# A change to a kernel

A Trainium2 kernel in raw Bass. Each change is traced through the code before it is run; then its result is given, and at the end why.

## The inputs

From the reference program:

~~~python
kernel_name = 'mk_macaron_d1_jaxref_r4_7f045b'
~~~

The reference program's inputs, by name, type and shape:

~~~text
L0_attn_hidden: float32 [8, 1024, 256]
L0_attn_Wk: float32 [64, 256]
L0_attn_Wv: float32 [64, 256]
L0_attn_Wq: float32 [64, 256]
L0_attn_Wo: float32 [256, 64]
L0_attn_ckw: float32 [64, 4]
L0_attn_ckb: float32 [64]
L0_attn_cvw: float32 [64, 4]
L0_attn_cvb: float32 [64]
L0_attn_cqw: float32 [64, 4]
L0_attn_cqb: float32 [64]
L0_attn_mW1: float32 [64, 64]
L0_attn_mW2: float32 [64, 64]
L0_attn_aW: float32 [64, 256]
L0_attn_ab: float32 [64]
L0_attn_eW: float32 [64, 256]
L0_attn_eb: float32 [64]
L0_attn_tW: float32 [64, 256]
L0_attn_tb: float32 [64]
L0_attn_norm_g: float32 [256]
L0_attn_gW: float32 [256, 256]
L0_attn_gb: float32 [256]
L0_ffn_gate_w: float32 [256, 8]
L0_ffn_w1: float32 [8, 256, 1024]
L0_ffn_w2: float32 [8, 1024, 256]
~~~

## The kernel

This version passes the check below. Parts that the changes do not touch are left out, as marked.

~~~python
from contextlib import ExitStack
import concourse.bass as bass
from concourse import mybir
F32 = mybir.dt.float32
F32R = mybir.dt.float32r
BF16 = mybir.dt.bfloat16
I32 = mybir.dt.int32
ALU = mybir.AluOpType
ACT = mybir.ActivationFunctionType
AX = mybir.AxisListType
P = 128
B, S, H = 8, 1024, 256
D = 64
CH = 128
NCH = S // CH
TOK = B * S
NT = TOK // P
KH = H // P
E, F, CAP = 8, 1024, 320
SLOTS = E * CAP
# ... lines 21 to 26 stand in the diff
BIG = 16384.0
TAPS = 4
BW = B * CH
class Semaphores(dict):
    def __init__(self, nc, ctx, prefix):
        self.nc, self.ctx, self.prefix = nc, ctx, prefix
    def __missing__(self, name):
        self[name] = self.ctx.enter_context(self.nc.semaphore(self.prefix + name))
        return self[name]
def bc(ap, shape):
    return ap.broadcast_to(shape)
def route(nc, sems, ctx, ps, t, name, weights):
    def sem(n):
        return sems[n]
    def sb(n, shape, dt):
        return ctx.enter_context(nc.sbuf_tensor(f"{name}_{n}", shape, dt))
    logits, ones_row = t["logits"], t["ones_row"]
    top = sb("top", [P, NT], F32)
    hit = sb("hit", [P, NT, E], F32)
    rank = sb("rank", [P, NT], F32)
    onehot = sb("onehot", [P, NT, E], BF16)
    total = sb("total", [P, NT, E], F32)
    running = sb("running", [P, NT, E], F32)
    place = sb("place", [P, NT, E], F32)
    pos = sb("pos", [P, NT], F32)
    over = sb("over", [P, NT], F32)
    slot = sb("slot", [P, NT], F32)
    slot_i = sb("slot_i", [P, NT], I32)
    row_i = sb("row_i", [P, NT], I32)
    col_i = sb("col_i", [P, NT], I32)
    row = sb("row", [P, NT], F32)
    col = sb("col", [P, NT], F32)
    row_hot = sb("row_hot", [P, NT, P], BF16)
    col_hot = sb("col_hot", [P, NT, 3, ST], BF16)
    found = sb("found", [P, 3, ST], F32)
    token = sb("token", [P, ST], F32)
    empty = sb("empty", [P, ST], F32)
    sc_f = sb("sc_f", [P, ST], F32)
    cum_ps = ps[:, 0, :].rearrange("p (n e) -> p n e", e=E)
    tot_ps = ps[:, 1, :].rearrange("p (n e) -> p n e", e=E)
    tab_ps = ps[:, 2, 0:3 * ST]
# ... lines 68 to 74 left out
    with nc.Block() as block:
        @block.sync
        def _(sp):
            for u in Weights.UNITS:
                weights.load(sp, 0, u)
        @block.vector
        def _(dve):
            v = nc.vector
            v.tensor_reduce(top[:], logits[:], AX.X, ALU.max).then_inc(chain, 1)
            dve.wait_ge(chain, 1)
            v.tensor_tensor(hit[:], logits[:], bc(top[:].unsqueeze(2), [P, NT, E]), ALU.is_equal).then_inc(chain, 1)
            dve.wait_ge(chain, 2)
            v.tensor_tensor(hit[:], hit[:], bc(t["rank_of_expert"][:].unsqueeze(1), [P, NT, E]),
# ... lines 88 to 91 left out
            v.tensor_tensor(onehot[:], hit[:], bc(rank[:].unsqueeze(2), [P, NT, E]),
# ... lines 93 to 96 left out
            for e in range(E):
# ... lines 98 to 101 left out
            v.tensor_tensor(running[:], running[:], total[:], ALU.subtract).then_inc(chain, 1)
# ... lines 103 to 110 left out
            v.tensor_scalar(slot[:], rank[:], -float(CAP), float(E * CAP) - 1.0, ALU.mult, ALU.add).then_inc(chain, 1)
# ... lines 112 to 129 left out
            for i in range(4):
                n = slice(i * QUARTER, (i + 1) * QUARTER)
# ... lines 132 to 144 left out
        def _(pe):
            pe.wait_ge(onehot_ready, 1)
            nc.tensor.matmul(ps[:, 0, :], t["upper"][:], onehot[:].rearrange("p n e -> p (n e)"), start=True, stop=True)
            nc.tensor.matmul(ps[:, 1, :], t["ones_bf"][:], onehot[:].rearrange("p n e -> p (n e)"), start=True,
# ... lines 149 to 152 left out
                    pe.wait_ge(row_hot_ready, n // QUARTER + 1)
                last = nc.tensor.matmul(tab_ps, row_hot[:, n, :], col_hot[:, n, :, :].rearrange("p a s -> p (a s)"),
                                        start=(n == 0), stop=(n == NT - 1))
            last.then_inc(table_ready, 1)
class Weights:
    UNITS = ("up", 0), ("up", 1), ("down", 0), ("down", 1)
    def __init__(self, nc, ctx, sems, t, name):
        def sb(n, unit, dt):
            shape = [P, KH, F] if unit[0] == "up" else [P, KF, H]
            return ctx.enter_context(nc.sbuf_tensor(f"{name}_{n}_{unit[0]}{unit[1]}", shape, dt))
        self.nc, self.t = nc, t
        self.raw = {u: sb("raw", u, F32) for u in self.UNITS}
        self.high = {u: sb("high", u, F32R) for u in self.UNITS}
        self.low = {u: sb("low", u, F32R) for u in self.UNITS}
        self.loaded = {u: sems[f"loaded_{u[0]}{u[1]}"] for u in self.UNITS}
        self.high_done = {u: sems[f"high_done_{u[0]}{u[1]}"] for u in self.UNITS}
        self.low_done = {u: sems[f"low_done_{u[0]}{u[1]}"] for u in self.UNITS}
    def load(self, sp, g, u):
        dram = self.t["w1" if u[0] == "up" else "w2"]
        sp.dma_start(self.raw[u][:], dram[bass.ds(g * 2 + u[1], 1), :, :].rearrange("o (k p) n -> p (o k) n", p=P)
                     ).then_inc(self.loaded[u], 16)
    def piece(self, w, u, f):
        return w[u][:, :, f * P:(f + 1) * P] if u[0] == "up" else w[u][:, f:f + 1, :]
def experts(nc, sems, ctx, ps, t, name, weights, rows_dram, result_dram, result_ready=None):
    def sem(n):
        return sems[n]
    def sb(n, shape, dt=F32):
        return ctx.enter_context(nc.sbuf_tensor(f"{name}_{n}", shape, dt))
    UP, DOWN = Weights.UNITS[0:2], Weights.UNITS[2:4]
    rows = sb("rows", [P, ST, H])
    stats = sb("stats", [P, PT, 6])
    moments = sb("moments", [P, PT, 2])
    rstd = sb("rstd", [P, PT])
    var_eps = sb("var_eps", [P, PT])
    spare = sb("spare", [P, 1])
    normed = sb("normed", [P, PT, H])
    normedT = sb("normedT", [P, KH, PT * P])
    normedT_high, normedT_low = sb("normedT_high", [P, KH, PT * P], F32R), sb("normedT_low", [P, KH, PT * P], F32R)
    lg = sb("lg", [P, PT, E])
# ... lines 192 to 198 stand in the diff
    stats_done = sem("stats_done")
    moments_done = sem("moments_done")
    rstd_done = sem("rstd_done")
    var_done = sem("var_done")
    normed_ready = sem("normed_ready")
    turned = sem("turned")
    turned_copied = sem("turned_copied")
    turned_split = sem("turned_split")
    logits_done = sem("logits_done")
    lg_copied = sem("lg_copied")
    lmax_done = sem("lmax_done")
    lg_shifted = sem("lg_shifted")
# ... lines 211 to 217 stand in the diff
    relu_split = sem("relu_split")
    y_done = [sem(f"y_done{i}") for i in range(2)]
    y_read = sem("y_read")
    padded = sem("padded")
    scattered = sem("pool_dma_scattered_" + name)
    YS = [[(0, 0, P, 0), (1, 0, P, P), (2, 0, D, 2 * P)], [(2, D, D, 0), (3, 0, P, P), (4, 0, P, 2 * P)]]
    NY = len(YS[0])
# ... lines 225 to 230 stand in the diff
                    weights.load(sp, g, u)
        @block.gpsimd
        def _(pool):
            def gather(g):
                for j in range(g * PT, (g + 1) * PT):
                    nc.gpsimd.indirect_dma_start(rows[:, j, :], None, rows_dram,
                                                 bass.IndirectOffsetOnAxis(t["gather_index"][:, j:j + 1], 0),
                                                 bounds_check=TOK - 1, oob_is_err=False).then_inc(gathered, 16)
            def power(g):
                pool.wait_ge(var_done, g + 1)
                nc.gpsimd.tensor_tensor(rstd[:], var_eps[:], t["minus_half"][:, 0:PT], ALU.pow).then_inc(rstd_done, 1)
            def scatter(g):
                for i in range(PT):
                    j = g * PT + i
                    pool.wait_ge(y_read, 2 * NY * g + (i + 1 if i < 2 else i + 2))
                    nc.gpsimd.indirect_dma_start(result_dram,
                                                 bass.IndirectOffsetOnAxis(t["scatter_index"][:, j:j + 1], 0),
                                                 rows[:, j, :], None,
# ... lines 249 to 255 stand in the diff
                pool.wait_ge(result_ready, 16)
            for g in range(PAIRS):
                if g + 1 < PAIRS:
                    power(g + 1)
                scatter(g)
            pool.wait_ge(scattered, 16 * ST)
        @block.vector
        def _(dve):
            v = nc.vector
            def norm(g):
                dve.wait_ge(gathered, 16 * PT * (g + 1))
                for i in range(PT):
                    v.bn_stats(stats[:, i, :], rows[:, bass.ds(g * PT + i, 1), :].rearrange("p o h -> p (o h)")
                               ).then_inc(stats_done, 1)
                dve.wait_ge(stats_done, PT * (g + 1))
                v.memset(spare[:], 0.0)
                for i in range(PT):
                    v.bn_aggr(moments[:, i, :], stats[:, i, :]).then_inc(moments_done, 1)
                dve.wait_ge(moments_done, PT * (g + 1))
# ... lines 275 to 293 stand in the diff
                v.tensor_reduce(lmax[:], lg[:], AX.X, ALU.max).then_inc(lmax_done, 1)
# ... lines 295 to 309 stand in the diff
                v.tensor_tensor(weights.piece(weights.low, u, f), weights.piece(weights.raw, u, f),
                                weights.piece(weights.high, u, f).bitcast(F32),
                                ALU.subtract).then_inc(weights.low_done[u], 1)
            def low_hidden(g, i, f):
                dve.wait_ge(relu_done, 2 * KF * g + KF * i + f + 1)
                v.scalar_tensor_tensor(hidden_low[i][:, f, i * D:], ps[:, 2 + (KF * i + f) % 3, 0:CAP], 0.0,
                                       hidden_high[i][:, f, i * D:].bitcast(F32), ALU.max,
                                       ALU.subtract).then_inc(relu_split, 1)
            def finish(g, i, j):
                tile, p0, n, _ = YS[i][j]
                dve.wait_ge(y_done[i], NY * g + j + 1)
                r = rows[p0:p0 + n, bass.ds(g * PT + tile, 1), :].rearrange("p o h -> p (o h)")
                v.scalar_tensor_tensor(r, ps[p0:p0 + n, 6 + (NY * i + j) % 2, 0:H],
# ... lines 323 to 331 stand in the diff
                    if not last:
# ... lines 333 to 364 stand in the diff
            pair(PAIRS - 1, False, True)
        @block.scalar
        def _(act):
            s = nc.scalar
            def high_piece(g, u, f, first):
                if f == 0:
                    act.wait_ge(weights.loaded[u], 16 * g + 16)
                if not first:
                    if u[0] == "up":
                        act.wait_ge(up_done[u[1]], KF * (g - 1) + f + 1)
                    elif f == 0:
# ... lines 376 to 389 stand in the diff
                if f == 0 and not first:
                    act.wait_ge(y_done[i], NY * g)
                act.wait_ge(up_done[i], KF * g + f + 1)
                s.activation(hidden_high[i][:, f, i * D:], ps[:, 2 + (KF * i + f) % 3, 0:CAP],
                             ACT.Relu).then_inc(relu_done, 1)
# ... lines 395 to 400 stand in the diff
                    if not last:
                        high_piece(g + 1, UP[0], f, False)
# ... lines 403 to 415 stand in the diff
            pair(PAIRS - 1, False, True)
        @block.tensor
        def _(pe):
            mm = nc.tensor.matmul
            def passes(dst, high_l, low_l, high_r, low_r, start, stop):
# ... lines 421 to 448 stand in the diff
                        pe.wait_ge(relu_split, 2 * KF * g + KF * i + f - 2)
                    for k in range(KH):
                        m, n = slice(f * P, (f + 1) * P), slice(i * CAP, (i + 1) * CAP)
                        last = passes(ps[:, 2 + (KF * i + f) % 3, 0:CAP], weights.high[UP[i]][:, k, m],
# ... lines 453 to 480 stand in the diff
            pair(PAIRS - 1, False, True)
def first_logits(nc, sems, ctx, ps, t, x_dram, xT_dram, x1_dram):
    def sem(n):
        return sems[n]
    GROUP = 1024
    PER = GROUP // P
    xt = [ctx.enter_context(nc.sbuf_tensor(f"xt{i}", [P, KH, GROUP], F32)) for i in range(2)]
    mean = ctx.enter_context(nc.sbuf_tensor("gate_mean", [P, E], F32))
    stage = ctx.enter_context(nc.sbuf_tensor("stage", [P, 2, P], F32))
    consts = sem("consts")
    x_copied = sem("x_copied")
    loaded = [sem(f"loaded{i}") for i in range(2)]
    mean_done = sem("mean_done")
    mean_copied = sem("mean_copied")
    centred = sem("centred")
    made = sem("made")
    read = sem("read")
    cast = sem("cast")
    loads = [(t["ident"][:], t["d_ident"]), (t["iota"][:], t["d_iota"]), (t["partition"][:], t["d_partition"]),
             (t["rank_of_expert"][:], t["d_rank"]), (t["gate_w"][:], t["d_gate_w"].rearrange("(k p) e -> p k e", p=P)),
             (stage[:, 0, :], t["d_upper"]), (t["mean_w"][:], t["d_mean_w"]), (stage[:, 1, :], t["d_ones"])]
    with nc.Block() as block:
        @block.sync
        def _(sp):
            def load(n, i):
                sp.dma_start(xt[i][:], xT_dram[:, bass.ds(n * GROUP, GROUP)].rearrange("(k p) n -> p k n", p=P)
                             ).then_inc(loaded[i], 16)
            for dst, src in loads:
                sp.dma_start(dst, src).then_inc(consts, 16)
            load(0, 0)
            load(1, 1)
            with sp.Fori(1, TOK // GROUP // 2) as n:
                for i in range(2):
                    sp.wait_ge(made, n * 2 + i - 1)
                    load(n * 2 + i, i)
        @block.gpsimd
        def _(pool):
            pool.dma_start(x1_dram.rearrange("(a b) h -> a (b h)", a=P), x_dram.rearrange("(a b) h -> a (b h)", a=P)
                           ).then_inc(x_copied, 16)
            pool.wait_ge(x_copied, 16)
        @block.vector
        def _(dve):
# ... lines 523 to 529 left out
            v.tensor_copy(mean[:], ps[:, 2, 0:E]).then_inc(mean_copied, 1)
            dve.wait_ge(mean_copied, 1)
            v.tensor_tensor(t["gate_c"][:], t["gate_w"][:], bc(mean[:].unsqueeze(1), [P, KH, E]),
                            ALU.subtract).then_inc(centred, 1)
            with dve.Fori(0, TOK // GROUP // 2) as n:
                for i in range(2):
                    dve.wait_ge(made, n * 2 + i + 1)
                    v.tensor_copy(t["logits"][:, bass.ds(n * (2 * PER) + i * PER, PER), :],
                                  ps[:, i, 0:PER * E].rearrange("p (n e) -> p n e", e=E)).then_inc(read, 1)
        @block.tensor
        def _(pe):
            pe.wait_ge(consts, 16 * len(loads))
            for k in range(KH):
                last = nc.tensor.matmul(ps[:, 2, 0:E], t["mean_w"][:], t["gate_w"][:, k, :], start=(k == 0),
                                        stop=(k == KH - 1))
            last.then_inc(mean_done, 1)
            pe.wait_ge(centred, 1)
            def group(n, i, first):
# ... lines 548 to 550 left out
                for j in range(PER):
                    for k in range(KH):
                        last = nc.tensor.matmul(ps[:, i, j * E:(j + 1) * E], xt[i][:, k, j * P:(j + 1) * P],
                                                t["gate_c"][:, k, :], start=(k == 0), stop=(k == KH - 1))
# ... lines 555 to 560 left out
def memory_attention(nc, sems, ctx, ps, t, x_dram, out_dram, d):
    def sem(n):
        return sems[n]
    def sb(n, shape, dt=F32):
        return ctx.enter_context(nc.sbuf_tensor(f"att_{n}", shape, dt))
# ... lines 566 to 569 left out
    w_kv, w_qq, w_ae = sb("w_kv", [P, KH, P]), sb("w_qq", [P, KH, P]), sb("w_ae", [P, KH, P])
    w_gt = sb("w_gt", [P, KH, H + D])
    w_o = sb("w_o", [D, H])
    conv_kv, conv_q = sb("conv_kv", [P, TAPS + 1]), sb("conv_q", [P, TAPS + 1])
    b_ae, b_t, b_g, norm_g = sb("b_ae", [P, 1]), sb("b_t", [P, D]), sb("b_g", [P, H]), sb("norm_g", [P, H])
    mean_a, mean_e = sb("mean_a", [P, P]), sb("mean_e", [P, P])
    fold, fold_low = sb("fold", [P, D]), sb("fold_low", [P, D])
    x_norm = sb("x_norm", [P, B, H])
    stats, moments, var_eps, rstd = sb("stats", [P, B, 6]), sb("moments", [P, B, 2]), sb("var_eps", [P, B]), sb("rstd", [P, B])
    xT = sb("xT", [P, KH, BW])
# ... lines 580 to 594 left out
    GATE, ENDS = two("GATE", [P, B, H]), two("ENDS", [P, B, 2])
    THETA, KNORM = two("THETA", [P, B]), two("KNORM", [P, B])
    x_res = sb("x_res", [P, B, H])
# ... lines 598 to 607 left out
    o_sq = squares[:].rearrange("p a b n -> p (a b n)")[:, 0:HALF * H].rearrange("p (b n) -> p b n", n=H)
    o_sum, o_mean, o_rs = sb("o_sum", [P, B]), sb("o_mean", [P, B]), sb("o_rs", [P, B])
    x2T = sb("x2T", [P, KH, BW])
# ... lines 611 to 631 left out
        sem(n) for n in ("state_made", "state_copied", "state_turned", "w2_copied", "gram_made", "gram_copied"))
    o_made, o_squared, o_meaned, o_rs_ready, gated_ready = (sem(n) for n in ("o_made", "o_squared", "o_meaned", "o_rs_ready", "gated_ready"))
    res_loaded, x2_ready, x2_stored, x2_turned, x2_turned_copied = (
        sem(n) for n in ("res_loaded", "x2_ready", "x2_stored", "x2_turned", "x2_turned_copied"))
# ... lines 636 to 649 left out
    A, BB, C, DD = (ps[:, 2 * i:2 * i + 2, :] for i in range(4))
    def wide(pair):
        return pair.rearrange("p a (b n) -> p (a b) n", n=CH)
    with nc.Block() as block:
        @block.sync
        def _(sp):
            def load_x(c):
                sp.dma_start(x_norm[:], step_of(x_v, c)).then_inc(x_loaded, 16)
            def load_res(c):
                sp.dma_start(x_res[:], step_of(x_v, c)).then_inc(res_loaded, 16)
            def store(c):
                sp.wait_ge(x2_ready, 2 * c + 2)
                sp.dma_start(step_of(out_v, c), x_res[:]).then_inc(x2_stored, 16)
            load_x(0)
            for dst, src in loads:
                sp.dma_start(dst, src).then_inc(consts, 16)
            load_res(0)
            with sp.Fori(0, NCH - 1) as c:
                store(c)
                sp.wait_ge(x2_stored, 16 * c + 16)
                sp.wait_ge(x2_turned, 2 * c + 2)
                load_res(c + 1)
            store(NCH - 1)
            sp.wait_ge(x2_stored, 16 * NCH)
        @block.gpsimd
        def _(pool):
# ... lines 676 to 698 left out
            def residual(c, par):
                pool.wait_ge(res_loaded, 16 * c + 16)
                for h in range(2):
                    n = slice(h * HALF, (h + 1) * HALF)
# ... lines 703 to 726 left out
        def _(dve):
            v = nc.vector
            def start():
# ... lines 730 to 736 left out
                v.tensor_tensor(w_gt[:, :, 0:H], w_gt[:, :, 0:H], bc(norm_g[:].unsqueeze(1), [P, KH, H]),
# ... lines 738 to 750 left out
            def normalise(c):
                dve.wait_ge(rstd_done, c + 1)
                for b in range(B):
                    v.tensor_scalar(x_norm[:, b, :], x_norm[:, b, :], moments[:, b, 0:1], rstd[:, b:b + 1],
                                    ALU.subtract, ALU.mult).then_inc(x_normed, 1)
            def convolve(c, par, first, very_first=False):
# ... lines 757 to 768 left out
                for n, j in enumerate(range(TAPS - 2, -1, -1)):
# ... lines 770 to 803 left out
            def gates(c, par, pairs, first):
                if not first:
                    dve.wait_ge(x2_ready, 2 * c - 2)
                for i in pairs:
                    dve.wait_ge(gate_made, 4 * c + i + 1)
                    src = A if i % 2 else BB
                    v.tensor_tensor(GATE[par][:, 2 * i:2 * i + 2, :], src[:, :, 0:H],
                                    bc(b_g[:].unsqueeze(1), [P, 2, H]), ALU.add)
                    v.tensor_tensor(theta_pre[:, 2 * i:2 * i + 2, :], src[:, :, H:H + D],
# ... lines 813 to 830 left out
            def hidden(c, first):
# ... lines 832 to 837 left out
                v.scalar_tensor_tensor(slope[:], sig_h[:], 1.0, hid[:], ALU.subtract, ALU.mult).then_inc(tmp_ready, 1)
                dve.wait_ge(tmp_ready, c + 1)
                v.tensor_tensor(slope[:], sig_h[:], slope[:], ALU.subtract).then_inc(slope_ready, 1)
# ... lines 841 to 873 left out
            def gated_output(c, par, h):
                n = slice(h * HALF, (h + 1) * HALF)
                dve.wait_ge(o_squared, B * c + HALF * (h + 1))
                v.tensor_scalar(o_mean[:, n], o_sum[:, n], 1.0 / H, EPS, ALU.mult, ALU.add).then_inc(o_meaned, 1)
                dve.wait_ge(o_rs_ready, 2 * c + h + 1)
                src = (BB if h else DD).rearrange("p a (b n) -> p (a b) n", n=H)
                for b in range(HALF):
                    bb = h * HALF + b
                    last = v.scalar_tensor_tensor(GATE[par][:, bb, :], src[:, b, :], o_rs[:, bb:bb + 1],
                                                  GATE[par][:, bb, :], ALU.mult, ALU.mult)
                last.then_inc(gated_ready, 1)
            def logits(c):
                dve.wait_ge(lg_made, c + 1)
                v.tensor_copy(t["logits"][:].rearrange("p (b c) e -> p b c e", c=NCH)[:, :, bass.ds(c, 1), :],
                              C[:, 0, 0:B * E].rearrange("p (b o e) -> p b o e", o=1, e=E)).then_inc(lg_read, 1)
            def step(c, par, first, last, norm_too=True):
# ... lines 890 to 893 left out
                if norm_too:
                    normalise(c + 2)
# ... lines 896 to 905 left out
                if not first:
                    logits(c - 1)
# ... lines 908 to 914 left out
            normalise(0)
# ... lines 916 to 922 left out
            normalise(1)
# ... lines 924 to 930 left out
            logits(NCH - 1)
        @block.scalar
        def _(act):
            s = nc.scalar
            def turned(c, first, load=True):
                if not first:
                    act.wait_ge(gate_made, 4 * c)
                for h, src in enumerate((A, BB)):
# ... lines 939 to 941 left out
                    s.copy(xT[:, :, h * HW:(h + 1) * HW], src).then_inc(x_turned_copied, 1)
            def kv_projection(c):
                act.wait_ge(halo_kv, c + 1)
                act.wait_ge(kv_made, c + 1)
                s.copy(raw_kv[:, :, TAPS - 1:], wide(A)).then_inc(kv_copied, 1)
            def q_projection(c):
                act.wait_ge(halo_q, c + 1)
                act.wait_ge(q_made, c + 1)
                s.copy(raw_q[:, :, TAPS - 1:], wide(BB)).then_inc(q_copied, 1)
# ... lines 951 to 981 left out
            def hidden_turned(c, par, first):
                act.wait_ge(hid_turned, c + 1)
                s.copy(KV[par][0:D, :, :], wide(C)[0:D, :, :]).then_inc(hid_turned_copied, 1)
# ... lines 985 to 994 left out
            def retrieve(c):
                act.wait_ge(ret_made, c + 1)
                s.copy(retrieved[:], wide(DD)[0:D, :, :]).then_inc(ret_copied, 1)
            def new_state(c, par):
                act.wait_ge(state_made, c + 1)
                new = wide(C)
                s.copy(state[1 - par][:, :, 0:D], new[:, :, 0:D])
                s.copy(state[1 - par][:, :, D:3 * D], new).then_inc(state_copied, 1)
                s.copy(read_w[0:D, :, 0:D], new[0:D, :, D:P]).then_inc(state_copied, 1)
# ... lines 1004 to 1006 left out
            def new_gram(n):
                act.wait_ge(gram_made, n + 1)
                s.copy(read_w[0:D, :, D:P],
                       C[0:D, 0, :].rearrange("p (b n) -> p b n", n=D)).then_inc(gram_copied, 1)
            def output_norms(c, first, h):
# ... lines 1012 to 1016 left out
                o = (BB if h else DD).rearrange("p a (b n) -> p (a b) n", n=H)
# ... lines 1018 to 1021 left out
            def result_turned(c, h):
                act.wait_ge(x2_turned, 2 * c + h + 1)
                s.copy(x2T[:, :, h * HW:(h + 1) * HW], DD).then_inc(x2_turned_copied, 1)
            def step(c, par, first, last, load=True):
                hidden(c, first)
                if not last:
                    turned(c + 1, False, load)
# ... lines 1029 to 1054 left out
            turned(0, True)
# ... lines 1056 to 1071 left out
        def _(pe):
            mm = nc.tensor.matmul
            def turn_x(c, first, out_before=True):
                for h, dst in enumerate((A, BB)):
# ... lines 1076 to 1080 left out
                    for b in range(HALF):
                        for k in range(KH):
# ... lines 1083 to 1085 left out
            def project(c, dst, w, done):
                for h in range(2):
                    for k in range(KH):
                        last = mm(dst[:, h, :], w[:, k, :], xT[:, k, h * HW:(h + 1) * HW], start=(k == 0),
                                  stop=(k == KH - 1))
# ... lines 1091 to 1099 left out
            def rates(c):
                pe.wait_ge(ae_sig, c + 1)
                pe.wait_ge(q_copied, c + 1)
                for dst, w in ((BB, mean_a), (A, mean_e)):
                    for h in range(2):
                        last = mm(dst[:, h, :], w[:], sig_ae[:, h * HW:(h + 1) * HW], start=True, stop=True)
                    last.then_inc(rates_made, 1)
            def gates(c, pairs):
                for i in pairs:
# ... lines 1109 to 1111 left out
                    elif i == 1:
# ... lines 1113 to 1115 left out
                    for j in range(2):
                        b = 2 * i + j
                        for k in range(KH):
                            last = mm(dst[:, j, 0:H + D], xT[:, k, b * CH:(b + 1) * CH], w_gt[:, k, :],
                                      start=(k == 0), stop=(k == KH - 1))
                    last.then_inc(gate_made, 1)
            def keys(c, par):
# ... lines 1123 to 1129 left out
                for b in range(B):
                    last = mm(wide(A)[:, b, :], KV[par][0:D, b, :], Q[0:D, b, :], start=True, stop=True)
                last.then_inc(qk_made, 1)
            def hidden(c, par, first):
# ... lines 1134 to 1138 left out
                for b in range(B):
                    last = mm(C[:, 0, b * D:(b + 1) * D], KV[par][0:D, b, :], state[par][0:D, b, 0:D], start=True, stop=True)
# ... lines 1141 to 1147 left out
            def residual(c, par):
                pe.wait_ge(hid_turned_copied, c + 1)
                pe.wait_ge(gram_copied, c + 1)
                for b in range(B):
                    last = mm(wide(C)[:, b, :], KV[par][:, b, :], read_w[:, b, :], start=True, stop=True)
                last.then_inc(res_made, 1)
            def second_hidden(c, par, first):
# ... lines 1155 to 1159 left out
                for b in range(B):
                    mm(wide(DD)[:, b, :], state[par][:, b, 0:2 * D], QAB[par][:, b, :], start=True, stop=False)
                    last = mm(wide(DD)[:, b, :], grad_w1[:, b, :, :].rearrange("p a n -> p (a n)"), P1[par][:, b, :],
                              start=False, stop=True)
                last.then_inc(pre2_made, 1)
            def second_scores(c, par):
                pe.wait_ge(hid2_ready, c + 1)
                for b in range(B):
                    last = mm(wide(DD)[:, b, :], KV[par][0:D, b, :], hid2[0:D, b, :], start=True, stop=True)
                last.then_inc(hh_made, 1)
            def retrieve(c, par):
                pe.wait_ge(hid2_ab_ready, c + 1)
                pe.wait_ge(p2_ready, c + 1)
                for b in range(B):
                    mm(wide(DD)[0:D, b, :], state[par][:, b, 2 * D:3 * D], hid2_ab[:, b, :], start=True, stop=False)
                    last = mm(wide(DD)[0:D, b, :], grad_w2[:, b, :], P2[:, b, :], start=False, stop=True)
                last.then_inc(ret_made, 1)
            def new_state(c, par):
# ... lines 1178 to 1181 left out
                for b in range(B):
                    dst = wide(C)[:, b, :]
                    mm(dst, MIX[par][:, b, :], state[par][:, b, D:3 * D], start=True, stop=False, skip_group_check=True)
                    mm(dst[:, 0:D], KM[par][:, b, :, :].rearrange("p a n -> p (a n)"), grad_w1[:, b, 0, :],
                       start=False, stop=False, skip_group_check=True)
                    last = mm(dst[:, D:P], hid_m[:, b, :, :].rearrange("p a n -> p (a n)"), grad_w2[:, b, :],
# ... lines 1188 to 1193 left out
            def gram(n):
                pe.wait_ge(consts, 16 * len(loads))
                pe.wait_ge(w2_copied, n + 1)
                for b in range(B):
                    w2 = read_w[D:P, b, D:P]
                    last = mm(C[0:D, 0, b * D:(b + 1) * D], w2, w2, start=True, stop=True)
                last.then_inc(gram_made, 1)
            def outputs(c, h, next_prep):
                if h == 0:
                    pe.wait_ge(ret_copied, c + 1)
                elif next_prep:
                    pe.wait_ge(knorm_ready, c + 2)
                dst = BB if h else DD
                for b in range(HALF):
                    last = mm(dst[:, b // 2, (b % 2) * H:(b % 2 + 1) * H], retrieved[:, h * HALF + b, :], w_o[:],
                              start=True, stop=True)
                last.then_inc(o_made, 1)
            def turn_result(c, h):
# ... lines 1212 to 1214 left out
                for b in range(HALF):
                    for k in range(KH):
# ... lines 1217 to 1219 left out
            def logits(c, grams):
                pe.wait_ge(x2_turned_copied, 2 * c + 2)
                pe.wait_ge(gram_copied, grams)
                for b in range(B):
                    for k in range(KH):
                        last = mm(C[:, 0, b * E:(b + 1) * E], x2T[:, k, b * CH:(b + 1) * CH], t["gate_c"][:, k, :],
                                  start=(k == 0), stop=(k == KH - 1))
                last.then_inc(lg_made, 1)
            def step(c, par, first, last):
# ... lines 1229 to 1257 left out
                if not first:
                    logits(c - 1, c + 2)
# ... lines 1260 to 1280 left out
            logits(NCH - 1, NCH + 1)
def build(nc, d):
    with ExitStack() as sems, ExitStack() as whole:
        def keep(n, shape, dt=F32):
            return whole.enter_context(nc.sbuf_tensor(n, shape, dt))
        ps = whole.enter_context(nc.psum_tensor("ps", [P, 8, 512], F32))
        t = {
            "ident": keep("ident", [P, P]), "iota": keep("iota", [P, P]), "partition": keep("partition", [P, 1]),
            "rank_of_expert": keep("rank_of_expert", [P, E]), "gate_w": keep("gate_w", [P, KH, E]),
            "gate_c": keep("gate_c", [P, KH, E]), "mean_w": keep("mean_w", [P, P]),
            "upper": keep("upper", [P, P], BF16), "ones_bf": keep("ones_bf", [P, P], BF16),
            "ones_row": keep("ones_row", [P, P]), "minus_half": keep("minus_half", [P, B]), "logits": keep("logits", [P, NT, E]),
# ... lines 1293 to 1295 left out
        for n in ("ident", "iota", "partition", "rank", "gate_w", "upper", "mean_w", "ones"):
            t["d_" + n] = d[n]
        x1 = nc.dram_tensor("x1", (TOK, H), F32, kind="Internal").ap()
        first = Semaphores(nc, sems, "first_")
        moe = Semaphores(nc, sems, "moe_")
        att = Semaphores(nc, sems, "att_")
        with ExitStack() as ctx:
            first_logits(nc, first, ctx, ps[:], t, d["x"], d["xT"], x1)
        with ExitStack() as outer:
            weights = Weights(nc, outer, moe, t, "weights1")
            with ExitStack() as ctx:
                route(nc, moe, ctx, ps[:], t, "route1", weights)
            with ExitStack() as ctx:
                experts(nc, moe, ctx, ps[:], t, "moe1", weights, d["x"], x1, first["x_copied"])
        with ExitStack() as ctx:
            memory_attention(nc, att, ctx, ps[:], t, x1, d["out"], d)
        with nc.Block() as block:
            @block.sync
            def _(sp):
                for n, s in moe.items():
                    if not n.startswith("pool_dma"):
                        sp.sem_clear(s)
        with ExitStack() as outer:
            weights = Weights(nc, outer, moe, t, "weights2")
            with ExitStack() as ctx:
                route(nc, moe, ctx, ps[:], t, "route2", weights)
            with ExitStack() as ctx:
                experts(nc, moe, ctx, ps[:], t, "moe2", weights, d["out"], d["out"])
def kernel(**inputs):
# ... lines 1325 to 1328 left out
    x = a["hidden"].reshape(TOK, H)
# ... lines 1330 to 1333 left out
    low = np.arange(P) >= D
    arrays = {
        "x": x, "xT": x.T,
        "gate_w": a["L0_ffn_gate_w"], "w1": a["L0_ffn_w1"], "w2": a["L0_ffn_w2"],
# ... lines 1338 to 1349 left out
        "rank": np.broadcast_to((E - np.arange(E)).astype(f)[None, :], (P, E)),
        "upper": np.triu(np.ones((P, P), f)), "ones": np.ones((P, P), f), "mean_w": np.full((P, P), 1.0 / H, f),
        "mean_a": np.where(low, 0.0, 1.0 / D).astype(f)[:, None] * np.ones((1, P), f),
        "mean_e": np.where(low, 1.0 / D, 0.0).astype(f)[:, None] * np.ones((1, P), f),
        "fold": np.concatenate([eye[:D, :D]] * 2, 0), "fold_low": np.concatenate([0 * eye[:D, :D], eye[:D, :D]], 0),
        "minus_i": np.broadcast_to(-eye[:D, None, :D], (D, B, D)),
        "ab_start": np.where(low, 0.0, 1.0).astype(f)[:, None],
# ... lines 1357 to 1360 left out
    d["out"] = nc.dram_tensor("out_x", (TOK, H), F32, kind="ExternalOutput").ap()
    build(nc, d)
    r = run_bass_kernel_spmd(nc, [{"in_" + k: v for k, v in arrays.items()}], core_ids=[0])
    return r.results[0]["out_x"].reshape(B, S, H)
~~~

## The check

Each version is built for the chip and then run in the instruction-level simulator with its race detector on. The run must end, and the outputs must be finite and agree with the reference within bounds. A version can fail by a data race, a semaphore race, a deadlock, NaN or inf, wrong values, a read of memory that it has not written, or a refusal by the build. The simulator fills memory that was never written with NaN and refuses most reads of bytes that still belong to an earlier tile.

## Change 1, to the kernel above

~~~diff
--- before.py
+++ after.py
@@ -21,6 +21,7 @@
 ST = SLOTS // P
 PAIRS = E // 2
 PT = ST // PAIRS
+TURNS = (PT + 1) // 2
 KF = F // P
 LN_EPS = 1e-5
 EPS = 1e-6
@@ -192,7 +193,7 @@
     lmax = sb("lmax", [P, PT])
     ex = sb("ex", [P, PT, E])
     den = sb("den", [P, PT])
-    prob, next_prob = sb("prob", [P, PT]), sb("next_prob", [P, PT])
+    prob = sb("prob", [P, PT])
     hidden_high = [sb(f"hidden_high{i}", [P, KF, i * D + CAP], F32R) for i in range(2)]
     hidden_low = [sb(f"hidden_low{i}", [P, KF, i * D + CAP], F32R) for i in range(2)]
     gathered = sem("pool_dma_gathered_" + name)
@@ -211,7 +212,6 @@
     exp_done = sem("exp_done")
     den_done = sem("den_done")
     inv_done = sem("inv_done")
-    next_prob_ready = sem("next_prob_ready")
     prob_ready = sem("prob_ready")
     up_done = [sem(f"up_done{i}") for i in range(2)]
     relu_done = sem("relu_done")
@@ -225,6 +225,7 @@
     with nc.Block() as block:
         @block.sync
         def _(sp):
+            sp.wait_ge(gathered, 16 * PT)
             with sp.Fori(1, PAIRS) as g:
                 for u in Weights.UNITS:
                     sp.wait_ge(weights.low_done[u], g * KF)
@@ -249,7 +250,7 @@
                                                  bounds_check=TOK - 1, oob_is_err=False).then_inc(scattered, 16)
             for g in range(PAIRS):
                 gather(g)
-                if g == 1:
+                if g == 0:
                     power(0)
                 pool.wait_ge(gathered, 16 * PT * (g + 1))
             if result_ready is not None:
@@ -275,19 +276,18 @@
                 v.tensor_scalar(var_eps[:], moments[:, :, 1], LN_EPS, None, ALU.add).then_inc(var_done, 1)
             def normalise(g, first):
                 if not first:
-                    dve.wait_ge(turned, PT * g)
+                    dve.wait_ge(turned, TURNS * g)
                 dve.wait_ge(rstd_done, g + 1)
                 for i in range(PT):
                     v.tensor_scalar(normed[:, i, :], rows[:, bass.ds(g * PT + i, 1), :].rearrange("p o h -> p (o h)"),
                                     moments[:, i, 0:1], rstd[:, i:i + 1], ALU.subtract,
                                     ALU.mult).then_inc(normed_ready, 1)
-            def split_turned(g):
-                for i in range(PT):
-                    dve.wait_ge(turned_copied, PT * g + i + 1)
-                    n = slice(i * P, (i + 1) * P)
-                    v.tensor_tensor(normedT_low[:, :, n], normedT[:, :, n], normedT_high[:, :, n].bitcast(F32),
-                                    ALU.subtract).then_inc(turned_split, 1)
-            def probability(g):
+            def split_turned(g, i):
+                dve.wait_ge(turned_copied, TURNS * g + i + 1)
+                n = slice(2 * i * P, min(2 * i + 2, PT) * P)
+                v.tensor_tensor(normedT_low[:, :, n], normedT[:, :, n], normedT_high[:, :, n].bitcast(F32),
+                                ALU.subtract).then_inc(turned_split, 1)
+            def shifted_logits(g):
                 dve.wait_ge(logits_done, g + 1)
                 v.tensor_copy(lg[:], ps[:, 5, 0:PT * E].rearrange("p (i e) -> p i e", e=E)).then_inc(lg_copied, 1)
                 dve.wait_ge(lg_copied, g + 1)
@@ -295,15 +295,15 @@
                 dve.wait_ge(lmax_done, g + 1)
                 v.tensor_tensor(lg[:], lg[:], bc(lmax[:].unsqueeze(2), [P, PT, E]),
                                 ALU.subtract).then_inc(lg_shifted, 1)
+            def probability(g, first):
                 dve.wait_ge(exp_done, g + 1)
                 v.tensor_reduce(den[:], ex[:], AX.X, ALU.add).then_inc(den_done, 1)
                 dve.wait_ge(den_done, g + 1)
-                v.reciprocal(next_prob[:], den[:]).then_inc(inv_done, 1)
-            def take_probability(g, first):
                 if not first:
                     dve.wait_ge(y_read, 2 * NY * g)
+                v.reciprocal(prob[:], den[:]).then_inc(inv_done, 1)
                 dve.wait_ge(inv_done, g + 1)
-                v.tensor_scalar(prob[:], next_prob[:], 0.5, None, ALU.mult).then_inc(prob_ready, 1)
+                v.tensor_scalar(prob[:], prob[:], 0.5, None, ALU.mult).then_inc(prob_ready, 1)
                 dve.wait_ge(prob_ready, g + 1)
             def low_piece(g, u, f):
                 dve.wait_ge(weights.high_done[u], KF * g + f + 1)
@@ -323,9 +323,12 @@
                                        prob[p0:p0 + n, tile:tile + 1], r, ALU.mult,
                                        ALU.add).then_inc(y_read, 1)
             def pair(g, first, last):
-                take_probability(g, first)
                 for f in range(KF):
                     low_hidden(g, 0, f)
+                    if f == 0:
+                        shifted_logits(g)
+                    elif f == 3:
+                        probability(g, first)
                     low_piece(g, DOWN[1], f)
                 for f in range(KF):
                     low_hidden(g, 1, f)
@@ -333,32 +336,37 @@
                         low_piece(g + 1, UP[0], f)
                 if not last:
                     norm(g + 1)
+                finish(g, 0, 0)
+                if not last:
+                    normalise(g + 1, False)
+                finish(g, 0, 1)
+                if not last:
                     for f in range(KF):
                         low_piece(g + 1, UP[1], f)
-                finish(g, 0, 0)
-                if not last:
-                    normalise(g + 1, False)
-                finish(g, 0, 1)
                 finish(g, 0, 2)
-                if not last:
-                    split_turned(g + 1)
-                    finish(g, 1, 0)
-                    probability(g + 1)
-                    for f in range(KF):
-                        low_piece(g + 1, DOWN[0], f)
-                else:
-                    finish(g, 1, 0)
-                finish(g, 1, 1)
-                finish(g, 1, 2)
-            v.memset(hidden_high[1][:, :, 0:D].bitcast(F32), 0.0).then_inc(padded, 1)
-            v.memset(hidden_low[1][:, :, 0:D].bitcast(F32), 0.0).then_inc(padded, 1)
-            for u in (UP[0], UP[1], DOWN[0]):
+                if last:
+                    for j in range(NY):
+                        finish(g, 1, j)
+                    return
+                for f in range(KF // 2):
+                    low_piece(g + 1, DOWN[0], f)
+                for j in range(NY):
+                    finish(g, 1, j)
+                    split_turned(g + 1, j)
+                    if j == 0:
+                        for f in range(KF // 2, KF):
+                            low_piece(g + 1, DOWN[0], f)
+            for u in (UP[0], UP[1]):
                 for f in range(KF):
                     low_piece(0, u, f)
             norm(0)
             normalise(0, True)
-            split_turned(0)
-            probability(0)
+            v.memset(hidden_high[1][:, :, 0:D].bitcast(F32), 0.0).then_inc(padded, 1)
+            for i in range(TURNS):
+                split_turned(0, i)
+            v.memset(hidden_low[1][:, :, 0:D].bitcast(F32), 0.0).then_inc(padded, 1)
+            for f in range(KF):
+                low_piece(0, DOWN[0], f)
             pair(0, True, False)
             with dve.Fori(1, PAIRS - 1) as g:
                 pair(g, False, False)
@@ -376,14 +384,15 @@
                         act.wait_ge(y_done[u[1]], NY * g)
                 s.copy(weights.piece(weights.high, u, f), weights.piece(weights.raw, u, f)
                        ).then_inc(weights.high_done[u], 1)
-            def turn(g, first):
-                if not first:
+            def turned_tiles(g, i, first):
+                if i == 0 and not first:
                     act.wait_ge(up_done[1], KF * g)
-                for i in range(PT):
-                    act.wait_ge(turned, PT * g + i + 1)
-                    src = ps[:, i % 2, 0:H].rearrange("p (k c) -> p k c", k=KH)
-                    s.copy(normedT[:, :, i * P:(i + 1) * P], src)
-                    s.copy(normedT_high[:, :, i * P:(i + 1) * P], src).then_inc(turned_copied, 1)
+                act.wait_ge(turned, TURNS * g + i + 1)
+                n = slice(2 * i * P, min(2 * i + 2, PT) * P)
+                src = ps[:, i % 2, 0:KH * (n.stop - n.start)].rearrange("p (k c) -> p k c", k=KH)
+                s.copy(normedT[:, :, n], src)
+                s.copy(normedT_high[:, :, n], src).then_inc(turned_copied, 1)
+            def exponentials(g):
                 act.wait_ge(lg_shifted, g + 1)
                 s.activation(ex[:], lg[:], ACT.Exp).then_inc(exp_done, 1)
             def relu(g, i, f, first):
@@ -395,6 +404,8 @@
             def pair(g, first, last):
                 for f in range(KF):
                     relu(g, 0, f, first)
+                    if f == 2:
+                        exponentials(g)
                     high_piece(g, DOWN[1], f, first)
                 for f in range(KF):
                     relu(g, 1, f, first)
@@ -403,13 +414,17 @@
                 if not last:
                     for f in range(KF):
                         high_piece(g + 1, UP[1], f, False)
-                    turn(g + 1, False)
                     for f in range(KF):
                         high_piece(g + 1, DOWN[0], f, False)
-            for u in (UP[0], UP[1], DOWN[0]):
+                    for i in range(TURNS):
+                        turned_tiles(g + 1, i, False)
+            for u in (UP[0], UP[1]):
                 for f in range(KF):
                     high_piece(0, u, f, True)
-            turn(0, True)
+            for i in range(TURNS):
+                turned_tiles(0, i, True)
+            for f in range(KF):
+                high_piece(0, DOWN[0], f, True)
             pair(0, True, False)
             with act.Fori(1, PAIRS - 1) as g:
                 pair(g, False, False)
@@ -421,28 +436,28 @@
                 mm(dst, high_l, high_r, start=start, stop=False)
                 mm(dst, high_l, low_r, start=False, stop=False)
                 return mm(dst, low_l, high_r, start=False, stop=stop)
-            def logits(g, i):
-                pe.wait_ge(turned_copied, PT * g + i + 1)
-                for k in range(KH):
-                    last = mm(ps[:, 5, i * E:(i + 1) * E], normedT[:, k, i * P:(i + 1) * P], t["gate_w"][:, k, :],
-                              start=(k == 0), stop=(k == KH - 1))
+            def logits(g, i, first):
+                pe.wait_ge(turned_copied, TURNS * g + i + 1)
+                if i == 0 and not first:
+                    pe.wait_ge(lg_copied, g)
+                for j in range(2 * i, min(2 * i + 2, PT)):
+                    for k in range(KH):
+                        last = mm(ps[:, 5, j * E:(j + 1) * E], normedT[:, k, j * P:(j + 1) * P], t["gate_w"][:, k, :],
+                                  start=(k == 0), stop=(k == KH - 1))
                 return last
-            def turn(g, first):
-                for i in range(PT):
-                    pe.wait_ge(normed_ready, PT * g + i + 1)
-                    if not first or i >= 2:
-                        pe.wait_ge(turned_copied, PT * g + i - 1)
-                    if i == 0 and not first:
-                        pe.wait_ge(lg_copied, g)
+            def turn(g, i, first):
+                tiles = range(2 * i, min(2 * i + 2, PT))
+                if i == 2 or i == 0 and not first:
+                    pe.wait_ge(turned_copied, TURNS * g + i // 2)
+                for j in tiles:
+                    pe.wait_ge(normed_ready, PT * g + j + 1)
                     for k in range(KH):
-                        last = nc.tensor.transpose(ps[:, i % 2, k * P:(k + 1) * P], normed[:, i, k * P:(k + 1) * P],
+                        at = (k * len(tiles) + j - 2 * i) * P
+                        last = nc.tensor.transpose(ps[:, i % 2, at:at + P], normed[:, j, k * P:(k + 1) * P],
                                                    t["ident"][:])
-                    last.then_inc(turned, 1)
-                    if i:
-                        logits(g, i - 1)
-                logits(g, PT - 1).then_inc(logits_done, 1)
+                last.then_inc(turned, 1)
             def up(g, i, first):
-                pe.wait_ge(turned_split, PT * g + (3 if i == 0 else PT))
+                pe.wait_ge(turned_split, TURNS * g + TURNS - 1 + i)
                 for f in range(KF):
                     pe.wait_ge(weights.low_done[UP[i]], KF * g + f + 1)
                     if KF * i + f >= 3 or not first:
@@ -453,28 +468,38 @@
                                       weights.low[UP[i]][:, k, m], normedT_high[:, k, n], normedT_low[:, k, n],
                                       k == 0, k == KH - 1)
                     last.then_inc(up_done[i], 1)
-            def down(g, i, first):
-                pe.wait_ge(weights.low_done[DOWN[i]], KF * g + KF)
-                pe.wait_ge(relu_split, 2 * KF * g + KF * (i + 1))
-                for j, (_, p0, n, c0) in enumerate(YS[i]):
-                    if not first or NY * i + j >= 2:
-                        pe.wait_ge(y_read, 2 * NY * g + NY * i + j - 1)
-                    if i == 1 and j == 0 and first:
-                        pe.wait_ge(padded, 2)
-                    for f in range(KF):
-                        c = slice(c0, c0 + p0 + n)
-                        last = passes(ps[0:p0 + n, 6 + (NY * i + j) % 2, 0:H], hidden_high[i][:, f, c],
-                                      hidden_low[i][:, f, c], weights.high[DOWN[i]][:, f, :],
-                                      weights.low[DOWN[i]][:, f, :], f == 0, f == KF - 1)
-                    last.then_inc(y_done[i], 1)
+            def down(g, i, j, first):
+                if j == 0:
+                    pe.wait_ge(weights.low_done[DOWN[i]], KF * g + KF)
+                    pe.wait_ge(relu_split, 2 * KF * g + KF * (i + 1))
+                if i == 1 and j == 0 and first:
+                    pe.wait_ge(padded, 2)
+                if not first or NY * i + j >= 2:
+                    pe.wait_ge(y_read, 2 * NY * g + NY * i + j - 1)
+                _, p0, n, c0 = YS[i][j]
+                c = slice(c0, c0 + p0 + n)
+                for f in range(KF):
+                    last = passes(ps[0:p0 + n, 6 + (NY * i + j) % 2, 0:H], hidden_high[i][:, f, c],
+                                  hidden_low[i][:, f, c], weights.high[DOWN[i]][:, f, :],
+                                  weights.low[DOWN[i]][:, f, :], f == 0, f == KF - 1)
+                last.then_inc(y_done[i], 1)
             def pair(g, first, last):
                 up(g, 0, first)
                 up(g, 1, first)
-                down(g, 0, first)
-                if not last:
-                    turn(g + 1, False)
-                down(g, 1, first)
-            turn(0, True)
+                for j in range(NY):
+                    down(g, 0, j, first)
+                for j in range(NY):
+                    down(g, 1, j, first)
+                    if not last:
+                        turn(g + 1, j, False)
+                        if j:
+                            logits(g + 1, j - 1, False)
+                if not last:
+                    logits(g + 1, TURNS - 1, False).then_inc(logits_done, 1)
+            for i in range(TURNS):
+                turn(0, i, True)
+                last = logits(0, i, True)
+            last.then_inc(logits_done, 1)
             pair(0, True, False)
             with pe.Fori(1, PAIRS - 1) as g:
                 pair(g, False, False)
~~~

### Trace

**Step 1. Hunks in order.**
- `TURNS = (PT + 1) // 2`. SLOTS is 2560, so ST = 20, PAIRS = 4, PT = 5 and TURNS = 3; KF = 8, KH = 2, NY = 3.
- `next_prob` and `next_prob_ready` go; `prob` alone remains.
- SP gains `wait_ge(gathered, 16 * PT)` before its weight loop.
- Pool runs `power(0)` at g == 0 instead of g == 1.
- DVE: `normalise` counts in TURNS; `split_turned(g, i)` handles two tiles; `probability` splits into `shifted_logits` and `probability`; `pair` is reordered; the `padded` memsets and DOWN[0] pieces move in the prologue.
- ACT: `turned_tiles` copies two tiles per bank (0, 1, 0); `exponentials` moves into `pair`; in `pair` the turned copies follow the DOWN[0] pieces.
- PE: `logits`, `turn` and `down` take a piece index and are interleaved; `up` waits on new counts.

**Step 2. Do the paired transposes fit and match their copies?**
PE writes `at = (k * len(tiles) + j - 2 * i) * P`. For i=0 the tiles are 0 and 1: k=0 gives 0 and 128, k=1 gives 256 and 384. The end is 512 fp32, which is one 2 KiB bank. ACT reads `ps[:, 0, 0:512]` as k=2, c=256 into `normedT[:, :, 0:256]`, so k=1 starts at 256. For i=2 there is one tile: `at` is 0 and 128, the slice is 512:640, the source is 0:256 with c=128. Layouts agree. The Trainium skill's PSUM page says transposes packed into one bank are fine because nothing accumulates.

**Step 3. Is a transpose bank overwritten before it is copied?**
`if i == 2 or i == 0 and not first: wait_ge(turned_copied, TURNS * g + i // 2)`. At g=0, i=2 waits for 1, the copy of bank 0. At g=1, i=0 waits for 3, all copies of g=0, bank 1 included, and i=1 follows it on PE. At g=3 the values are 9 and 10. ACT reads after `turned >= 3g+i+1`, carried by the last transpose of the piece, and PE matmuls complete in program order. Closed by that wait.

**Step 4. normed, normedT and the splits.**
`normalise(g+1)` overwrites `normed` after `turned >= 3(g+1)`: 3, 6, 9, the totals after `turn(g, 2)`.
`turned_tiles(g+1, 0)` waits `up_done[1] >= 8(g+1)`; by then up(g) has read both splits, and logits(g) is earlier on PE. DVE's reads of `normedT` in `split_turned(g)` precede because `up` waited on `turned_split`.
`up(g, 0)` waits 3g+2: two splits cover columns 0:512, and it reads 0:320. `up(g, 1)` waits 3g+3, covering 640. The two ACT copies carry one increment on the second; ACT is strict FIFO by the skill, so the first is ahead of it.

**Step 5. Bank 5 logits.**
Each tile's group (k=0, k=1) finishes before the next one starts, so a start that clears the bank's bits harms no open group. `logits(g+1, 0, False)` waits `lg_copied >= g+1`, which `shifted_logits(g)` raises in the f == 0 trip of pair(g). DVE reads after `logits_done >= g+1`; that increment sits on the last matmul of piece 2, once per pair: prologue 1, then 2, 3, 4. Exact.

**Step 6. Softmax buffers without `next_prob`.**
Can the reciprocal into `prob` overtake an earlier `finish`? `wait_ge(y_read, 2 * NY * g)` stands before `v.reciprocal(prob...)`, so all six reads of pair g-1 are complete. The in-place halving waits `inv_done`, and `prob_ready` is waited before any `finish`. For `lg`: `shifted_logits(g+1)` writes after DVE waited `exp_done >= g+1`. For `ex`: `exponentials(g+1)` waits `lg_shifted >= g+2`, reached after DVE waited `den_done` for g. `lmax` and `den` have their waits as well.
Order across engines: ACT's exponentials come after relu f=2 and need DVE's f=0 work, which needs relu f=0 only. DVE's f=3 needs relu 3, which ACT does after exponentials. No cycle.

**Step 7. Does the moved Pool power or SP wait hang?**
Pool issues gather(0), then waits `var_done >= 1`. DVE's `norm(0)` needs `gathered >= 80`, from gather(0) alone, and the UP pieces, whose first loads were issued in `route`. Pool then waits 80 before gather(1), so counts of two gathers never mix: 80, 160, 240, 320. SP's 80 depends on the first gather only. Later `power(g+1)` precedes `scatter(g)`, and `scatter(g)` needs only y_read of pair g. Overwriting `rstd` waits `var_done`, which DVE raises after `normalise` in FIFO order; `var_eps` is rewritten after `rstd_done` was waited.

**Step 8. Late memsets.**
`hidden_high[1][:, :, 0:D]` is read only by down(·, 1, 0) with columns 0:128; later pieces start at 128. PE waits `padded >= 2` on the first one. ACT's relu and `low_hidden` write from column 64, so bytes are disjoint. Both memsets come before pair(0) on DVE.

**Step 9. Prologue for deadlock.**
DVE: UP lows, norm, normalise, memset, splits 0–2, memset, DOWN[0] lows. ACT: UP highs, three turned copies, DOWN[0] highs. PE: turn 0, logits 0, turn 1, logits 1, turn 2, logits 2. Turn i needs normed tiles up to 2i+2; logits i needs copy i+1; ACT needs turn i. The chain moves forward only.

**Step 10. Middle trip, g=1.**
PE after the ups: down(0,0) needs y_read 5; (0,1) 6; (0,2) 7; (1,0) 8, turn(2,0); (1,1) 9, turn(2,1), logits(2,0); (1,2) 10, turn(2,2), logits 1, 2.
DVE: norm(2), finish(0,0) gives 7, normalise(2), finish(0,1) gives 8, UP[1] lows, finish(0,2) gives 9, DOWN[0] lows 0–3, finish(1,0) gives 10, split 0, DOWN[0] lows 4–7, finish(1,1), split 1, finish(1,2), split 2.
ACT: UP[1] highs need `up_done[1]`; DOWN[0] highs need `y_done[0] >= 6`, which is down(0,2), which needs 7. All are available before finish(0,2) is required to go further. Then turned copy 0 needs turn(2,0), which needs y_read 8. Split 0 needs copy 0; down(1,2) needs 10, raised before split 0. Turn(2,2) needs turned_copied 7, copy 0 of g=2. Nothing waits backwards.
In the last trip `if last` runs three finishes and returns; PE skips turns, ACT skips the highs and turned copies of g+1, so counts end in step.

**Step 11. Weight and result hazards.**
DOWN[0] low(g+1) is written after ACT's high piece, which waited `y_done[0] = 3(g+1)`, all of down(g, 0). UP[1] is guarded per f by `up_done[1]`. Output banks 6 and 7: index q = 3i+j waits 6g+q-1, so the earlier read at q-2 of the same bank is done, including q=0 against previous q=4. `y_read` order is unchanged, so Pool's scatter counts 1, 2, 4, 5, 6 still name the right tiles.

**Step 12. Forecast.**
No fault was found. The riskiest new access is the paired transpose into bank 0 for i=2, closed by `pe.wait_ge(turned_copied, TURNS * g + i // 2)`; next is the direct reciprocal into `prob`, closed by the `y_read` wait. SBUF only shrinks. The remaining doubt lies in the unprinted lines. The version is expected to pass.

Verdict before the run: it passes the check (chance of passing: 88 in 100).

### Result

The version passed the check.

## Why change 1 passed

A near version deadlocked:

~~~text
DeadlockException: Deadlock detected!
simulate(): machine quiescent with 46 timeline(s) still parked — deadlock:
  core 0 I-1353: parked on SemWait { wait: SyncWait { sync_type: semaphore, id: 134, ant_name: Some("moe_turned"), wait_mode: sem_ge_imm, wait_value: Some(4), wait_reg: None }, receive_overhead_ns: 8 }
  core 0 I-1791: parked on SemWait { wait: SyncWait { sync_type: semaphore, id: 151, ant_name: Some("moe_y_read"), wait_mode: sem_ge_imm, wait_value: Some(2), wait_reg: None }, receive_overhead_ns: 29 }
[cut]
~~~

From that version to this one:

~~~diff
--- before.py
+++ after.py
@@ -277,5 +277,5 @@
             def normalise(g, first):
                 if not first:
-                    dve.wait_ge(turned, PT * g)
+                    dve.wait_ge(turned, TURNS * g)
                 dve.wait_ge(rstd_done, g + 1)
                 for i in range(PT):
@@ -448,6 +448,6 @@
             def turn(g, i, first):
                 tiles = range(2 * i, min(2 * i + 2, PT))
-                if not first or i >= 2:
-                    pe.wait_ge(turned_copied, TURNS * g + i - 1)
+                if i == 2 or i == 0 and not first:
+                    pe.wait_ge(turned_copied, TURNS * g + i // 2)
                 for j in tiles:
                     pe.wait_ge(normed_ready, PT * g + j + 1)
~~~

The easiest place to break was the changed unit of `turned`. PE now raises it once per `turn(g, i, first)`, so 3 times per pair where the old kernel raised it 5 times. `normalise` must wait for the total so far, and `dve.wait_ge(turned, TURNS * g)` does: 3, 6, 9.

The near version kept `PT * g`. By the code, `normalise(1, False)` then waits for 5 while only 3 have been raised. More come only from `turn(1, ...)`, which PE issues after `down(0, 1, 0)`; that waits for `y_read` 2. DVE raised 1 in `finish(0, 0, 0)` and is stuck before `finish(0, 0, 1)`.

The message fits. `moe_turned` at 4 is ACT's `TURNS * g + i + 1` for g=1, i=0. `moe_y_read` at 2 is either PE's `down(0, 1, 0)` or Pool's second scatter; the message does not say which. DVE's wait for 5 is not in the printed part, so its link is likely. The rule, a wait no increment can reach, comes from the code.

The other differing line decides nothing here: `logits(g, 2, ...)` already waited on PE for all copies of pair g, so the old i=0 wait for 2 was covered, and i=2 waits for 4 in both versions at g=1. That line alone: not run.

On a chip. No chip run of this version is shown, and a pass in the simulator leaves that open.

The trace in hindsight. Step 4 decided it: it counted "3, 6, 9, the totals after `turn(g, 2)`", exactly what the near version lacked. Step 10 traced a middle trip without meeting a backward wait. Step 9 has one slip: "Turn i needs normed tiles up to 2i+2" gives 6 for i=2, while the last piece waits for 5; the order it concludes still holds. Step 12 ranked the bank 0 reuse and `prob` as riskiest, and left out the `turned` wait that the near run shows to be fatal. The pass settles, for the simulator, the doubt over unprinted lines.

To carry over. When a change batches work so that a semaphore is raised fewer times per round, recount every wait on that semaphore on every engine, the buffer-reuse wait in the first repeated round included.
